# A change to a kernel

A Trainium2 kernel in raw Bass. Each change is traced through the code before it is run; then its result is given, and at the end why.

## The kernel

This version passes the check below. Parts that the changes do not touch are left out, as marked.

~~~python
import math
from contextlib import ExitStack
import numpy as np
import concourse.bass as bass
from concourse import mybir
N_SUBLAYERS = tuple(range(1, 13))
ALU = mybir.AluOpType
ACT = mybir.ActivationFunctionType
F32 = mybir.dt.float32
BF16 = mybir.dt.bfloat16
I32 = mybir.dt.int32
U8 = mybir.dt.uint8
U32 = mybir.dt.uint32
AX_X = mybir.AxisListType.X
B, S, D = 128, 64, 128
TOKENS = B * S
TILE = 128
TILES = TOKENS // TILE
CHUNK = 512
CHUNKS = TOKENS // CHUNK
PER = CHUNK // TILE
HEADS = 16
HD = D // HEADS
FF = 512
# ... lines 25 to 58 left out
def done(step, times=1, extra=0):
# ... lines 60 to 62 left out
def landed(step, dmas=1):
# ... lines 64 to 67 left out
        self.step, self.per, self.k = step, per, 0
    def next(self):
        self.k += 1
        assert self.k <= self.per
        return nth(self.step, self.per, self.k)
def run_loop(eng, per, count, body, first=2, last=1):
    turns = count // per
# ... lines 75 to 80 left out
class Net:
# ... lines 82 to 100 left out
    def load_stream(self, sp, hold_for_clearing=False):
        rows = self.dram["x"].rearrange("(t p) d -> p t d", p=128)
        first = 0
        for n, tiles in enumerate(LOAD_TILES):
            some, cols = slice(first, first + tiles), slice(TILE * first, TILE * (first + tiles))
# ... lines 106 to 108 left out
            sp.dma_start(self.x_tok[:, some, :], rows[:, some, :]).then_inc(self.tok_loaded[n], 16)
# ... lines 110 to 140 left out
def tile_cols(step, width=TILE):
    return bass.ds(step.n * width, width)
class Tail:
# ... lines 144 to 172 left out
    def inverse_std(self, pool, t):
        p = t.u % 2
        pool.wait_ge(self.moments, done(t))
        hold(pool)
        pool.tensor_scalar(self.ve[:, p, :], self.mv[:, p, 1:2], LN_EPS, None, ALU.add).then_inc(self.ve_done, 1)
        pool.wait_ge(self.ve_done, done(t))
        hold(pool)
        if t.shift(-2).exists:
            pool.wait_ge(self.normed, done(t.shift(-2)))
            hold(pool)
        pool.tensor_tensor(self.rstd[:, p, :], self.ve[:, p, :], self.net.minus_half[:, 0:1], ALU.pow)\
            .then_inc(self.rstd_done, 1)
# ... lines 185 to 194 left out
    def transpose(self, pe, t, bank):
        if self.final:
            return
        pe.wait_ge(self.normed, done(t))
        if t.shift(-1).exists:
            pe.wait_ge(self.xT_copied, done(t.shift(-1)))
        pe.transpose(bank, self.xn[:, t.u % 2, :], self.net.ident[:, :]).then_inc(self.xT_ready, 1)
    def copy_transposed(self, act, t, bank):
        if self.final:
            return
        act.wait_ge(self.xT_ready, done(t))
        if t.shift(-2).exists:
            act.wait_ge(self.stored[t.shift(-2).u % 2], landed(t.shift(-2), self.stores))
        act.activation(self.xT[:, t.u % 2, :], bank, ACT.Copy).then_inc(self.xT_copied, 1)
    def store(self, sp, t):
        p = t.u % 2
        sp.wait_ge(self.normed, done(t))
        hold(sp)
        if self.final:
            sp.dma_start(self.net.dram["out"][bass.ds(t.n * TILE, TILE), :], self.xn[:, p, :]).then_inc(self.stored[p], 16)
            return
        sp.dma_start(self.net.x_tok[:, bass.ds(t.n, 1), :], self.xn[:, p:p + 1, :]).then_inc(self.stored[p], 16)
        sp.wait_ge(self.xT_copied, done(t))
        hold(sp)
        sp.dma_start(self.net.x_T[:, tile_cols(t)], self.xT[:, p, :]).then_inc(self.stored[p], 16)
# ... lines 220 to 275 left out
class ChunkTail:
# ... lines 277 to 312 left out
    def inverse_std(self, pool, c):
        p = c.u % 2
        pool.wait_ge(self.moments_done, done(c))
        hold(pool)
        pool.tensor_scalar(self.ve[:, :], self.mv[:, p, :, 1], LN_EPS, None, ALU.add).then_inc(self.ve_done, 1)
        pool.wait_ge(self.ve_done, done(c))
        hold(pool)
        pool.tensor_tensor(self.rstd[:, p, :], self.ve[:, :], self.net.minus_half[:, 0:PER], ALU.pow)\
            .then_inc(self.rstd_done, 1)
        if self.on_act:
            pool.tensor_scalar(self.minus_mean[:, :], self.mv[:, p, :, 0], -1.0, None, ALU.mult).then_inc(self.mean_done, 1)
            pool.wait_ge(self.rstd_done, done(c))
            hold(pool)
            pool.wait_ge(self.mean_done, done(c))
            hold(pool)
            pool.tensor_tensor(self.shift[:, p, :], self.minus_mean[:, :], self.rstd[:, p, :], ALU.mult)\
                .then_inc(self.shift_done, 1)
# ... lines 330 to 353 left out
    def transpose(self, pe, c, bank):
        if self.final:
            return
        pe.wait_ge(self.normed, done(c))
        if c.shift(-1).exists:
            pe.wait_ge(self.xT_copied, done(c.shift(-1)))
        for k in range(PER):
            last = pe.transpose(bank[:, TILE * k:TILE * k + TILE], self.xn[:, c.u % 2, k, :], self.net.ident[:, :])
        last.then_inc(self.xT_ready, 1)
    def copy_transposed(self, act, c, bank):
        if self.final:
            return
        act.wait_ge(self.xT_ready, done(c))
        if c.shift(-2).exists:
            act.wait_ge(self.stored[c.shift(-2).u % 2], landed(c.shift(-2), self.stores))
        act.activation(self.xT[:, c.u % 2, :], bank[:, :], ACT.Copy).then_inc(self.xT_copied, 1)
    def store(self, sp, c):
        p = c.u % 2
        sp.wait_ge(self.normed, done(c))
        hold(sp)
        if self.final:
            out = self.net.dram["out"].rearrange("(t p) d -> p t d", p=TILE)
            sp.dma_start(out[:, bass.ds(c.n * PER, PER), :], self.xn[:, p, :, :]).then_inc(self.stored[p], 16)
            return
        sp.dma_start(self.net.x_tok[:, bass.ds(c.n * PER, PER), :], self.xn[:, p, :, :]).then_inc(self.stored[p], 16)
        sp.wait_ge(self.xT_copied, done(c))
        hold(sp)
        sp.dma_start(self.net.x_T[:, tile_cols(c, CHUNK)], self.xT[:, p, :]).then_inc(self.stored[p], 16)
# ... lines 382 to 400 left out
    def next(self):
        self.n += 1
        return self.n
def over(x, n):
    return x.rearrange("p (o e) -> p o e", o=1).to_broadcast([x.shape[0], n, x.shape[1]])
class RowTail:
# ... lines 407 to 433 left out
    def inverse_std(self, pool, c):
        p = c % 2
        pool.wait_ge(self.moments_done, c + 1)
        if c >= 2:
            pool.wait_ge(self.rstd_done, c - 1)
        pool.tensor_scalar(self.ve[:, p, :], self.mv[:, p, :, 1], LN_EPS, None, ALU.add).then_inc(self.ve_done, 1)
        pool.wait_ge(self.ve_done, c + 1)
        pool.tensor_tensor(self.rstd[:, p, :], self.ve[:, p, :], self.net.minus_half[:, 0:PER], ALU.pow)\
            .then_inc(self.rstd_done, 1)
        if self.on_act:
            if c >= 2:
                pool.wait_ge(self.shift_done, c - 1)
            pool.tensor_scalar(self.minus_mean[:, p, :], self.mv[:, p, :, 0], -1.0, None, ALU.mult).then_inc(self.mean_done, 1)
            pool.wait_ge(self.rstd_done, c + 1)
            pool.wait_ge(self.mean_done, c + 1)
            pool.tensor_tensor(self.shift[:, p, :], self.minus_mean[:, p, :], self.rstd[:, p, :], ALU.mult)\
                .then_inc(self.shift_done, 1)
# ... lines 451 to 472 left out
    def transpose(self, pe, c, bank):
        if self.final:
            return
        pe.wait_ge(self.normed, c + 1)
        if c >= 1:
            pe.wait_ge(self.xT_copied, c)
        for k in range(PER):
            last = pe.transpose(bank[:, TILE * k:TILE * k + TILE], self.net.x_tok[:, PER * c + k, :], self.net.ident[:, :])
        last.then_inc(self.xT_ready, 1)
    def copy_transposed(self, act, c, bank):
        if self.final:
            return
        act.wait_ge(self.xT_ready, c + 1)
        act.activation(self.net.x_T[:, CHUNK * c:CHUNK * c + CHUNK], bank[:, :], ACT.Copy).then_inc(self.xT_copied, 1)
    def store(self, sp, c):
        if not self.final:
            return
        sp.wait_ge(self.normed, c + 1)
        out = self.net.dram["out"].rearrange("(t p) d -> p t d", p=TILE)
        sp.dma_start(out[:, PER * c:PER * c + PER, :], self.xn[:, c % 2, :, :]).then_inc(self.stored[c % 2], 16)
# ... lines 493 to 496 left out
def slot_tiles(top, tiles):
    return top * tiles // (SLOT_TILE // TILE) + EXPERTS - 1
def moe(net, final, name, gate_w, experts, gelu, gate_b=None, top=1, sizes=(TILES,), hand_over=False):
    nc, dram = net.nc, net.dram
    E, SPAN = EXPERTS, SLOT_TILE // TILE
    parts = len(sizes)
    origin = [sum(sizes[:n]) for n in range(parts)]
    NTS = [slot_tiles(top, k) for k in sizes]
    reach = [sum(NTS[:n]) for n in range(parts + 1)]
    K, NT, J = max(sizes), max(NTS), sum(NTS)
    chunks = [list(range(o // PER, (o + k) // PER)) for o, k in zip(origin, sizes)]
    part_of = {c: n for n, some in enumerate(chunks) for c in some}
    tile_of = [(n, m) for n, count in enumerate(NTS) for m in range(count)]
# ... lines 510 to 517 left out
    gate_b_s = sub.row(gate_b, E) if gate_b is not None else None
    before = sub.load([128, 128], dram["c_before"])
    place = sub.load([128, E], dram["c_place"])
    start = sub.load([128, NT], dram["c_start"][:, 0:NT])
    restart = {k: sub.load([128, E, k], dram["c_restart"][:, :, 0:k]) for k in sorted(set(sizes))}
    yield
    with ExitStack() as kept, ExitStack() as ctx:
        sub.ctx = kept
        slots = sub.sb("slots", [128, parts, top, K], U32)
        weights = sub.sb("weights", [128, parts, top, K])
        y_in = sub.sb("token_y", [128, 2, PER, top, D])
        tail = RowTail(sub, final)
# ... lines 530 to 534 left out
        hot = sb("hot", [128, top, K, E])
        chosen = sb("chosen", wide) if top == 2 else hot[:, 0, :, :]
        rest = sb("rest", wide)
        best, first = sb("best", [128, K]), sb("first", [128, K])
# ... lines 539 to 541 left out
        slot_f = sb("slot_f", [128, top, K])
        exps = sb("exps", wide) if top == 1 else sb("exps", [128, K])
# ... lines 544 to 548 left out
        carry = sb("carry", [128, parts + 1, E])
        behind = sb("behind", [128, NT, E])
        expert_f, expert_of = sb("expert_f", [128, NT]), sb("expert_of", [128, parts, NT], I32)
# ... lines 552 to 559 left out
        route_bank, rank_bank, count_bank = bank("route_ps"), bank("rank_ps"), bank("count_ps")
# ... lines 561 to 564 left out
        scattered = [sem(f"rows_scattered{n}") for n in range(parts)]
        w_landed = [sem(f"expert_landed{n}") for n in range(RING)]
        downs_landed = sem("expert_down_landed")
        x_landed = [sem(f"slot_x_landed{n}") for n in range(XRING)]
        turned, turned_copied = sem("slot_x_turned"), sem("slot_xT_copied")
        hid_ready, hid_done = sem("hid_ready"), sem("hid_done")
        out_ready, out_done = sem("out_ready"), sem("out_done")
        y_stored = [sem(f"slot_y_stored{q}") for q in range(YRING)]
        gathered = [sem("token_y_landed_even"), sem("token_y_landed_odd")]
        half_summed = sem("half_summed")
# ... lines 575 to 586 stand in the diff
            if c >= 2:
                dve.wait_ge(tail.normed, c - 1)
            for r in range(top):
                if r:
                    dve.wait_ge(half_summed, c + 1)
                for k in range(PER):
                    t = PER * c + k - origin[part]
                    base_row = net.x_tok[:, PER * c + k, :] if r == 0 else tail.r[:, p, k, :]
                    last = dve.scalar_tensor_tensor(tail.r[:, p, k, :], y_in[:, p, k, r, :], weights[:, part, r, t:t + 1],
                                                    base_row, ALU.mult, ALU.add)
                last.then_inc(tail.summed if r == top - 1 else half_summed, 1)
            tail.moments(dve, c)
        def gather(pool, c, some):
            p, part = c % 2, part_of[c]
            if c == chunks[part][0] and 0 in some:
                for q in range(YRING):
                    pool.wait_ge(y_stored[q], 16 * ((reach[part + 1] + YRING - 1 - q) // YRING))
            if c >= 2 and 0 in some:
                pool.wait_ge(tail.summed, c - 1)
            for k in some:
                for r in range(top):
                    t = PER * c + k - origin[part]
                    pool.indirect_dma_start(y_in[:, p, k, r, :], None, slot_y[part][0:NTS[part] * SLOT_TILE, :],
                                            bass.IndirectOffsetOnAxis(slots[:, part, r, t:t + 1], 0))\
                        .then_inc(gathered[p], 16)
        with nc.Block() as block:
            @block.vector
            def _(dve):
# ... lines 615 to 617 left out
                def choose(part):
                    n = sizes[part]
                    dve.wait_ge(routed, part + 1)
                    got = route_bank[:, 0:n * E].rearrange("p (k e) -> p k e", k=n)
                    if part:
                        dve.wait_ge(exp_done, part)
                    if gate_b_s is not None:
# ... lines 625 to 632 left out
                    if top == 1:
# ... lines 634 to 638 left out
                    dve.tensor_reduce(first[:, 0:n], ties[:, 0:n, :], AX_X, ALU.min).then_inc(steps, 1)
# ... lines 640 to 642 left out
                    dve.tensor_tensor(hot[:, 0, 0:n, :], over(place[:, :], n), narrow(first[:, 0:n]), ALU.is_equal).then_inc(steps, 1)
                    dve.wait_ge(steps, count.next())
                    if top == 2:
# ... lines 646 to 663 left out
                def plan(part):
                    n, nt = sizes[part], NTS[part]
# ... lines 666 to 687 left out
                    if top == 1 and parts > 1:
# ... lines 689 to 695 left out
                    if top == 1:
# ... lines 697 to 711 left out
                    for r in range(top):
# ... lines 713 to 717 left out
                def weigh(part):
                    n = sizes[part]
                    dve.wait_ge(exp_done, part + 1)
                    if top == 2:
# ... lines 722 to 727 left out
                    if top == 2:
# ... lines 729 to 736 left out
                def evict(j):
# ... lines 738 to 741 left out
                    dve.tensor_tensor(y_out[:, q, :, :], out_bank[j % 2][:, 0:SLOT_TILE].rearrange("p (s d) -> p s d", s=SPAN),
                                      over(wall[:, j % RING, FF + FB:RW], SPAN), ALU.add)\
                        .then_inc(out_done, 1)
# ... lines 745 to 748 left out
                for part in range(parts):
# ... lines 750 to 752 left out
                for j in range(J):
                    evict(j)
                    if j in after_tile:
                        combine(dve, after_tile[j])
                    if j - 1 in after_tile:
                        tail.normalise(dve, after_tile[j - 1])
# ... lines 759 to 765 left out
            def _(sp):
# ... lines 767 to 772 left out
                def load_expert(j):
                    if j >= RING:
                        sp.wait_ge(out_done, j - RING + 1)
                    part, n = tile_of[j]
                    if n == 0:
                        sp.wait_ge(planned, 2 * part + 1)
                    e = sp.value_load(expert_of[0:1, part, n:n + 1], min_val=0, max_val=E - 1)
                    sp.dma_start(wall[:, j % RING:j % RING + 1, :].rearrange("p o w -> p (o w)"),
                                 experts[bass.ds(e, 1), :, 0:RW].rearrange("o p w -> p (o w)"))\
                        .then_inc(w_landed[j % RING], 16)
                def load_slots(j):
# ... lines 784 to 786 left out
                    if n == 0:
                        sp.wait_ge(scattered[part], 16 * top * sizes[part])
                    sp.dma_start(x_in[:, j % XRING, :, :], slot_x[part][SLOT_TILE * n:SLOT_TILE * n + SLOT_TILE, :]
                                 .rearrange("(s p) d -> p s d", p=128)).then_inc(x_landed[j % XRING], 16)
                def store_slots(j):
                    part, n = tile_of[j]
                    sp.wait_ge(out_done, j + 1)
                    sp.dma_start(slot_y[part][SLOT_TILE * n:SLOT_TILE * n + SLOT_TILE, :]
                                 .rearrange("(s p) d -> p s d", p=128), y_out[:, j % YRING, :, :])\
                        .then_inc(y_stored[j % YRING], 16)
                for j in range(5):
                    load_expert(j)
# ... lines 799 to 811 stand in the diff
            @block.tensor
            def _(pe):
                sub.await_weights(pe)
                net.await_constants(pe)
                def route(part):
                    net.await_columns(pe, part)
                    if part:
                        pe.wait_ge(steps, n_steps["logits", part - 1])
                    for t in range(sizes[part]):
                        n = origin[part] + t
                        for b in range(2):
                            lane = slice(S * b, S * b + S)
                            last = pe.matmul(route_bank[lane, E * t:E * t + E], net.x_T[:, TILE * n + S * b:TILE * n + S * b + S],
                                             gate_s[:, :], start=True, stop=True)
                    last.then_inc(routed, 1)
                def count(part):
# ... lines 828 to 830 left out
                    n = sizes[part] * E
                    m = (hot[:, 0, 0:sizes[part], :] if top == 1 else chosen[:, 0:sizes[part], :]).rearrange("p k e -> p (k e)")
# ... lines 833 to 835 left out
                def turn(m):
                    if m >= 1:
                        pe.wait_ge(turned_copied, m)
                    for j in range(2 * m, min(2 * m + 2, J)):
# ... lines 840 to 844 left out
                def hidden(j):
                    pe.wait_ge(w_landed[j % RING], 16 * (j // RING + 1))
                    pe.wait_ge(turned_copied, j // 2 + 1)
                    if j == 1:
                        pe.wait_ge(steps, n_steps["rank", parts - 1])
# ... lines 850 to 863 left out
                def output(j):
# ... lines 865 to 867 left out
                    if j >= 2:
                        pe.wait_ge(out_done, j - 1)
# ... lines 870 to 877 left out
                for part in range(parts):
                    route(part)
                    count(part)
                turn(0)
                hidden(0)
                hidden(1)
                turn(1)
                for j in range(J):
                    if j % 2 == 0 and j + 4 < J:
                        turn(j // 2 + 2)
# ... lines 888 to 895 stand in the diff
            def _(act):
                if net.at == 0:
                    net.await_columns(act, 0)
                    net.clear_slots(act, 0)
                sub.await_weights(act)
                for part in range(parts):
                    act.wait_ge(steps, n_steps["exp", part])
                    if top == 2:
                        act.activation(exps[:, 0:sizes[part]], second[:, 0:sizes[part]], ACT.Exp).then_inc(exp_done, 1)
                    else:
                        act.activation(exps[:, 0:sizes[part], :], shifted[:, 0:sizes[part], :], ACT.Exp).then_inc(exp_done, 1)
                    if net.at == 0 and part + 1 < parts:
                        net.await_columns(act, part + 1)
                        net.clear_slots(act, part + 1)
                def copy_turned(m):
# ... lines 911 to 913 left out
                    n = SLOT_TILE * min(2, J - 2 * m)
# ... lines 915 to 922 left out
                                       bias=wall[:, j % RING, FF + b:FF + b + 1]).then_inc(hid_done, 1)
                copy_turned(0)
                activate(0)
                activate(1)
                copy_turned(1)
                for j in range(J):
                    if j % 2 == 0 and j + 4 < J:
# ... lines 930 to 1008 stand in the diff
class Tile:
    def __init__(self, c, k):
        self.c, self.k = c, k
        self.p = k % 2
    def shift(self, d):
        q, k = divmod(self.k + d, PER)
        return Tile(self.c.shift(q) if q else self.c, k)
# ... lines 1016 to 1020 left out
    def nth(self, times=1, m=None):
        return nth(self.c, PER * times, self.k * times + (times if m is None else m))
def attention(net, final, name, wq, wk, wv, dv=HD, bq=None, bk=None, bv=None, wo=None, bo=None,
# ... lines 1024 to 1027 left out
    diff = lambdas is not None
    late = 1 if diff else 0
    V_AT = PER - VP if lambdas is not None else PER - 1 - VP
# ... lines 1031 to 1033 left out
    for r, w in enumerate(wk if isinstance(wk, list) else []):
# ... lines 1035 to 1038 left out
    for r, w in enumerate(wv):
        sub.loads.append((wv_s[:, r, :] if len(w.shape) == 2 else wv_s[:, r, :].rearrange("p (k d) -> p k d", k=8), w))
    column = "(p o) -> p o"
    bq_s = sub.load([128, 1], bq.rearrange(column, o=1)) if bq is not None else None
    bk_s = sub.load([128, 1], bk.rearrange(column, o=1)) if bk is not None else None
    wo_s = sub.load([128, 128], wo) if wo is not None else None
    bv_s = sub.load([128, 1], bv.rearrange(column, o=1)) if wo is not None and bv is not None else None
    row = bo if wo is not None else bv
    row_s = sub.row(row, D) if row is not None else None
# ... lines 1048 to 1059 left out
    if diff:
        lam_in = sub.weight([128, 4, HD])
        for k, v in enumerate(lambdas):
            sub.loads.append((lam_in[:, k, :], v.rearrange("(o n) -> o n", o=1).to_broadcast([128, HD])))
    yield
    with ExitStack() as ctx:
# ... lines 1066 to 1079 left out
        x_res = sb("x_res", [128, 2, PER, D]) if row is not None else x_in
        q_T, k_T = sb("q_T", [128, 2, CHUNK]), sb("k_T", [128, 2, CHUNK])
        parts = sb("qk_parts", [128, 4, CHUNK]) if rope else None
# ... lines 1083 to 1096 left out
        tail = ChunkTail(sub, final, on_act=on_act)
# ... lines 1098 to 1115 left out
        first = Tile(first_chunks()[0], 0)
# ... lines 1117 to 1119 left out
        def chunk_turns(eng, body):
# ... lines 1121 to 1123 left out
            run_loop(eng, 2, CHUNKS, turn, first=2, last=1)
        with nc.Block() as block:
            @block.sync
            def _(sp):
# ... lines 1128 to 1148 left out
                def load_rows(c):
                    p = c.u % 2
                    if c.shift(-2).exists:
                        sp.wait_ge(biased if row is not None else tail.summed, done(c.shift(-2)))
                        hold(sp)
                    sp.dma_start(x_in[:, p, :, :], net.x_tok[:, bass.ds(c.n * PER, PER), :]).then_inc(rows_loaded[p], 16)
                def body(c):
# ... lines 1156 to 1159 left out
                    if c.shift(-2 - late).inside(CHUNKS):
                        tail.store(sp, c.shift(-2 - late))
# ... lines 1162 to 1167 left out
                for n in range(2 + late):
                    tail.store(sp, end.shift(n - 2 - late))
                tail.all_stored(sp)
            @block.tensor
            def _(pe):
# ... lines 1173 to 1175 left out
                def project(c, n):
# ... lines 1177 to 1187 left out
                    if n == 0:
                        if c.shift(-3 - late).inside(CHUNKS) and wo is not None:
# ... lines 1190 to 1194 left out
                def project_values(c, n):
# ... lines 1196 to 1203 left out
                    else:
                        pe.wait_ge(q_copied, done(c))
                        if wo is not None and c.shift(-2 - late).inside(CHUNKS):
# ... lines 1207 to 1291 left out
                def turn_rows(c):
                    if c.shift(3 + late).inside(CHUNKS) and not rope:
                        pe.wait_ge(v_copied, done(c.shift(3), 2 * VP))
                    elif wo is not None:
                        pe.wait_ge(oT_copied, done(c.shift(1) if c.shift(1).inside(CHUNKS) else c))
                    tail.transpose(pe, c, near)
                def body(c):
                    for k in range(PER):
# ... lines 1300 to 1307 left out
                        if k == 2 and wo is not None and c.shift(-1 - late).inside(CHUNKS):
# ... lines 1309 to 1332 left out
            def _(act):
# ... lines 1334 to 1350 left out
                def copy_values(c, n):
# ... lines 1352 to 1356 left out
                    for r in range(2):
                        half = slice(64 * r, 64 * r + 64)
# ... lines 1359 to 1385 left out
                def body(c):
                    for k in range(PER):
# ... lines 1388 to 1395 left out
                        if k == 2 and wo is not None and c.shift(-1 - late).inside(CHUNKS):
                            copy_output(c.shift(-1 - late))
                        if k == 3 and rope and c.shift(-2 - late).inside(CHUNKS):
                            tail.copy_transposed(act, c.shift(-2 - late), near)
# ... lines 1400 to 1406 left out
                        if k == 3 and not rope and c.shift(-2 - late).inside(CHUNKS):
                            tail.copy_transposed(act, c.shift(-2 - late), near)
                if not rope:
                    copy_projected(first.c)
                for n in range(VP):
                    copy_values(first.c, n)
                for g in range(2):
                    exponentials(first, g)
# ... lines 1415 to 1417 left out
                for n in range(late + 1):
                    if wo is not None:
# ... lines 1420 to 1422 left out
                    tail.copy_transposed(act, last.c.shift(n - late - 1), near)
                if on_act:
                    tail.normalise_act(act, last.c)
                tail.copy_transposed(act, last.c, near)
            @block.vector
            def _(dve):
# ... lines 1429 to 1446 left out
                def rope_products(c, n):
                    for j, (ready, src) in enumerate(((q_ready, near), (k_ready, far))):
# ... lines 1449 to 1452 left out
                        dve.tensor_tensor(parts[:, a, :].rearrange("p (b s) -> p b s", s=S),
# ... lines 1454 to 1467 left out
                def heads_output(t):
                    dve.wait_ge(mixed, t.nth())
                    if diff:
# ... lines 1471 to 1478 left out
                        pairs = o_pairs[:, :, :].rearrange("p (k r) d -> p k r d", r=2)
# ... lines 1480 to 1482 left out
                        dve.scalar_tensor_tensor(o_diff[:, t.c.u % 2, t.k, :].rearrange("p (k d) -> p k d", k=8), pairs[:, :, 1, :],
                                                 neg_lam[:, 1:2], pairs[:, :, 0, :], ALU.mult, ALU.add).then_inc(o_ready, 1)
# ... lines 1485 to 1488 left out
                    if t.c.shift(-2).exists:
                        if wo is not None:
# ... lines 1491 to 1504 left out
                def residual(c):
                    p = c.u % 2
                    if wo is not None:
# ... lines 1508 to 1510 left out
                    if row is not None:
# ... lines 1512 to 1516 left out
                    y = per_tile(far[:, :]) if wo is not None else o_heads[:, p, :, :]
# ... lines 1518 to 1535 left out
                if rope:
                    for n in range(QK):
                        rope_products(first.c, n)
                shift_scores(first)
# ... lines 1540 to 1550 left out
            def _(pool):
# ... lines 1552 to 1574 left out
                def add_rope(c):
# ... lines 1576 to 1581 left out
                    pool.tensor_tensor(q_T[:, p, :], parts[:, 0, :], parts[:, 2, :], ALU.add).then_inc(q_copied, 1)
                    pool.tensor_tensor(k_T[:, p, :], parts[:, 1, :], parts[:, 3, :], ALU.add).then_inc(k_copied, 1)
# ... lines 1584 to 1604 left out
                def inverse_rms(c, h):
                    keep = (1.0 - LAMBDA_INIT) ** 2
                    half = slice(16 * h, 16 * h + 16)
# ... lines 1608 to 1620 left out
                    pool.tensor_tensor(rms_inv[:, half], ms_eps[:, half], minus_half[:, half], ALU.pow).then_inc(rms_done, 1)
# ... lines 1622 to 1630 left out
                def body(c):
                    for k in range(PER):
# ... lines 1633 to 1646 left out
                        if k == 1 and c.shift(-2 - late).inside(CHUNKS):
                            tail.inverse_std(pool, c.shift(-2 - late))
                        if k == 3 and row is not None and c.shift(-late).inside(CHUNKS):
                            bias_residual(c.shift(-late))
                if moving_mask:
                    make_mask(first.c)
                if rope:
                    add_rope(first.c)
                spread_keys(first)
                spread_keys(first.shift(1))
                chunk_turns(pool, body)
                if late and row is not None:
# ... lines 1659 to 1662 left out
                for n in range(2 + late):
# ... lines 1664 to 1667 left out
                    tail.inverse_std(pool, last.c.shift(n - 1 - late))
# ... lines 1669 to 1675 left out
            if 0 <= i - lag < CHUNKS:
                stage(i - lag)
def finish(sub, sp, tail):
    for c in range(CHUNKS):
        tail.store(sp, c)
    tail.all_stored(sp)
class Late:
    def __init__(self, tail, first, vector, tensor, scalar, gpsimd):
# ... lines 1684 to 1690 stand in the diff
        self.vector, self.sync, self.tensor, self.scalar, self.gpsimd = vector, sync, tensor, scalar, gpsimd
def stores(sp, tail):
    return [(0, lambda c: tail.store(sp, c))]
def chained(net, sublayers, offset, giver=None):
    if giver:
        next(giver)
    for sublayer in sublayers:
        next(sublayer)
    yield
    late = next(giver) if giver else None
# ... lines 1701 to 1708 left out
    def joined(first, second):
        return first + [(lag + offset, stage) for lag, stage in second]
    with net.nc.Block() as block:
# ... lines 1712 to 1715 left out
        def _(sp):
            if subs[0] is net.sublayers[0]:
# ... lines 1718 to 1723 left out
            if subs[-1] is not net.sublayers[-1]:
                net.sublayers[net.sublayers.index(subs[-1]) + 1].start_loads(sp)
# ... lines 1726 to 1742 left out
def single_head(net, final, name):
# ... lines 1744 to 1751 left out
    before = yield
    with ExitStack() as ctx:
# ... lines 1754 to 1764 left out
        tail = RowTail(sub, final, on_act=True)
# ... lines 1766 to 1779 left out
        def tensor(pe):
            sub.await_weights(pe)
            def project(c):
                if before and c >= before.first:
# ... lines 1784 to 1828 left out
        def scalar(act):
# ... lines 1830 to 1849 left out
            def exponentials(c):
# ... lines 1851 to 1854 left out
                for b in range(2):
                    half = slice(S * b, S * b + S)
                    act.activation(probs[half, c % 2, :, half], shifted[half, c % 2, :, :], ACT.Exp, scale=scale)\
                        .then_inc(exped, 1)
            return [(-2, copy_projected), (0, copy_turned), (-1, exponentials), (2, lambda c: tail.normalise_act(act, c)),
                    (3, lambda c: tail.copy_transposed(act, c, xT_bank))]
# ... lines 1861 to 1893 left out
        def gpsimd(pool):
            pool.memset(probs[:, :, :, :], 0.0).then_inc(cleared, 1)
            sub.await_weights(pool)
            def bias_residual(c):
                if before and c >= before.first:
# ... lines 1899 to 1903 left out
            return [(0, bias_residual), (1, lambda c: tail.inverse_std(pool, c))]
# ... lines 1905 to 1908 left out
def ternary_ffn(net, final, name):
# ... lines 1910 to 1916 left out
    before = yield
    with ExitStack() as ctx:
# ... lines 1919 to 1921 left out
        above, below, step = (sb(f"{what}", [128, 2, FF]) for what in ("above", "below", "step"))
        lane_sum, mean, half = sb("lane_sum", [128, 2]), sb("mean", [128, 2]), sb("half", [128, 2, 2])
        hid = sb("hid", [128, 2, FB, CHUNK])
        x_res = sb("x_res", [128, 2, PER, D])
        tail = RowTail(sub, final)
# ... lines 1927 to 1991 left out
        def vector(dve):
            flat = [w_s[0][:, :], w_s[1][:, :, :].rearrange("p b d -> p (b d)")]
            def compare(r):
                dve.tensor_scalar(above[:, r, :], flat[r], half[:, r, 0:1], None, ALU.is_gt).then_inc(bounds, 1)
                dve.tensor_scalar(below[:, r, :], flat[r], half[:, r, 1:2], None, ALU.is_lt).then_inc(bounds, 1)
            def difference(r):
                dve.wait_ge(bounds, 2 * r + 2)
                dve.tensor_tensor(step[:, r, :], above[:, r, :], below[:, r, :], ALU.subtract).then_inc(stepped, 1)
            def round_off(r):
                dve.wait_ge(stepped, r + 1)
                dve.tensor_tensor(above[:, r, :], step[:, r, :], flat[r], ALU.subtract).then_inc(leftover, 1)
                dve.wait_ge(leftover, r + 1)
                dve.tensor_tensor(tern[r][:, :], above[:, r, :], flat[r], ALU.add).then_inc(tern_ready, 1)
            def prepare(c):
# ... lines 2006 to 2010 left out
                if c == 3:
# ... lines 2012 to 2015 left out
                    dve.tensor_scalar(half[:, :, 0], mean[:, :], 0.5, None, ALU.mult).then_inc(half_done, 1)
                    dve.tensor_scalar(half[:, :, 1], mean[:, :], -0.5, None, ALU.mult).then_inc(half_done, 1)
# ... lines 2018 to 2042 left out
def gated_scan(net, final, name):
# ... lines 2044 to 2047 left out
    before = yield
    with ExitStack() as ctx:
# ... lines 2050 to 2056 left out
        tail = RowTail(sub, final, on_act=True)
# ... lines 2058 to 2068 left out
        gated, restarted, scanned, out_done = sem("gate_ready"), sem("gate_restarted"), sem("scan_done"), sem("out_done")
# ... lines 2070 to 2072 left out
        def tensor(pe):
# ... lines 2074 to 2082 left out
            def project(c):
# ... lines 2084 to 2086 left out
                if c >= 2:
                    pe.wait_ge(out_done, c - 1)
# ... lines 2089 to 2100 left out
            def turn_out(c):
                pe.wait_ge(out_done, c + 1)
# ... lines 2103 to 2139 left out
        def vector(dve):
# ... lines 2141 to 2148 left out
            def scan(c):
# ... lines 2150 to 2160 left out
                dve.tensor_tensor(out[:, p, :], q_bank[p][:, :], h[:, p, :], ALU.mult).then_inc(out_done, 1)
# ... lines 2162 to 2186 left out
def moe_small(net, final, name, w_up, w_down):
    nc, dram = net.nc, net.dram
    E, H, PARTS = 32, 32, 2
    K = TILES // PARTS
    NT = K + E
    J = NT // 4
# ... lines 2193 to 2201 left out
    before = sub.load([128, 128], dram["c_before"])
# ... lines 2203 to 2206 left out
    with ExitStack() as ctx:
# ... lines 2208 to 2211 left out
        best, first = sb("best", [128, K]), sb("first", [128, K])
# ... lines 2213 to 2226 left out
        tail = RowTail(sub, final)
        out_banks = ctx.enter_context(nc.psum_tensor(f"{name}_out_ps", [128, 4, 512], F32))
        route_bank, count_bank = [out_banks[:, 0, :], out_banks[:, 1, :]], [out_banks[:, 2, :], out_banks[:, 3, :]]
# ... lines 2230 to 2240 left out
        out_ready, out_done = sem("out_ready"), sem("out_done")
# ... lines 2242 to 2246 left out
        late = list(range(PC, CHUNKS))
        with nc.Block() as block:
            @block.vector
            def _(dve):
                count = Count()
                def step(op):
                    op.then_inc(steps, 1)
                    dve.wait_ge(steps, count.next())
                def choose(part):
                    dve.wait_ge(routed, part + 1)
                    for h in range(2):
                        some = slice(h * K // 2, (h + 1) * K // 2)
# ... lines 2259 to 2270 left out
                def plan(part):
                    dve.wait_ge(ranked, part + 1)
                    for h in range(2):
                        some = slice(h * K // 2, (h + 1) * K // 2)
# ... lines 2275 to 2286 left out
                    for h in range(2):
                        some = slice(h * K // 2, (h + 1) * K // 2)
# ... lines 2289 to 2299 left out
                def evict(j):
# ... lines 2301 to 2304 left out
                    dve.tensor_copy(y_out[:, q, :, :], out_banks[:, :, 0:D]).then_inc(out_done, 1)
# ... lines 2306 to 2330 left out
            def load_expert(eng, j, g):
                part, n = divmod(j, J)
                at = 4 * n + g
                if j >= RING:
                    eng.wait_ge(out_ready, j - RING + 1)
                if n == 0:
                    eng.wait_ge(planned, 2 * part + 2)
                e = eng.value_load(expert_of[0:1, part, at:at + 1], min_val=0, max_val=E - 1)
                eng.dma_start(up[:, j % RING, g, :], w_up[bass.ds(e, 1), :, :].rearrange("o p h -> p (o h)"))\
                    .then_inc(w_landed[j % RING], 16)
                eng.dma_start(down[H * g:H * g + H, j % RING, :], w_down[bass.ds(e, 1), :, :].rearrange("o p w -> p (o w)"))\
                    .then_inc(w_landed[j % RING], 16)
            @block.sync
            def _(sp):
# ... lines 2345 to 2354 left out
                def store_slots(j):
                    part, n = divmod(j, J)
                    sp.wait_ge(out_done, j + 1)
# ... lines 2358 to 2378 left out
            def _(pe):
# ... lines 2380 to 2418 left out
                def output(j):
                    if j >= 1:
                        pe.wait_ge(out_done, j)
# ... lines 2422 to 2474 left out
            def _(pool):
                for n in range(2):
                    pool.wait_ge(net.cleared[1 + n], 16)
                for part in range(PARTS):
                    pool.wait_ge(planned, 2 * part + 1)
                    for t in range(K):
                        if part and t:
                            pool.wait_ge(out_done, J * (part - 1) + 1 + t * (J - 6) // K)
                        pool.indirect_dma_start(slot_x[part][:, :], bass.IndirectOffsetOnAxis(slots[:, part, t:t + 1], 0),
                                                net.x_tok[:, part * K + t, :], None).then_inc(scattered[part], 16)
                def gather(c):
                    p, part = c % 2, c // PC
                    if c % PC == 0:
                        for q in range(2):
                            pool.wait_ge(y_stored[q], 16 * (((part + 1) * J + 1 - q) // 2))
                    if c >= 2:
                        pool.wait_ge(tail.summed, c - 1)
                    for k in range(PER):
                        t = PER * (c % PC) + k
                        pool.indirect_dma_start(y_in[:, p, k, :], None, slot_y[part][0:NT * TILE, :],
                                                bass.IndirectOffsetOnAxis(slots[:, part, t:t + 1], 0)).then_inc(gathered[p], 16)
# ... lines 2496 to 2501 left out
def conv_moe(net, final, name):
    nc, dram = net.nc, net.dram
    E, K, HID = EXPERTS, 3, 32
# ... lines 2505 to 2528 left out
    before = yield
    with ExitStack() as ctx:
# ... lines 2531 to 2539 left out
        index = sb("index", [128, PER, 2])
        hot, both, apart = sb("hot", [128, 2, PER, E]), sb("both", wide), sb("apart", wide)
# ... lines 2542 to 2551 left out
        tail = RowTail(sub, final)
        minus_mean, shift_by = sb("minus_mean", [128, PER]), sb("minus_mean_rstd", [128, 2, PER])
        pw_bank, route_bank = bank("pw"), bank("route")
# ... lines 2555 to 2567 left out
        def vector(dve):
# ... lines 2569 to 2586 left out
            def rank(c):
# ... lines 2588 to 2605 left out
                dve.tensor_copy(index[:, :, :], index8[:, :, 0:2]).then_inc(r_steps, 1)
                dve.wait_ge(r_steps, count.next())
            def mix_two(c):
# ... lines 2609 to 2615 left out
                dve.tensor_tensor(apart[:, :, :], hot[:, 1, :, :], hot[:, 0, :, :], ALU.subtract).then_inc(r_steps, 1)
# ... lines 2617 to 2619 left out
                dve.tensor_tensor(lean[:, :, :], apart[:, :, :], spread_last(tilt[:, :], E), ALU.mult).then_inc(r_steps, 1)
# ... lines 2621 to 2832 left out
        def gpsimd(pool):
# ... lines 2834 to 2863 left out
            def inverse_std(c):
                tail.inverse_std(pool, c)
                if c >= 1:
                    pool.wait_ge(shift_done, c)
                pool.tensor_scalar(minus_mean[:, :], tail.mv[:, c % 2, :, 0], -1.0, None, ALU.mult).then_inc(mean_done, 1)
                pool.wait_ge(mean_done, c + 1)
                pool.wait_ge(tail.rstd_done, c + 1)
                if c >= 2:
                    pool.wait_ge(tail.normed, c - 1)
                pool.tensor_tensor(shift_by[:, c % 2, :], minus_mean[:, :], tail.rstd[:, c % 2, :], ALU.mult)\
                    .then_inc(shift_done, 1)
# ... lines 2875 to 2879 left out
def constants():
# ... lines 2881 to 2900 left out
    parts = [cos * length * root, cos / length, sin * sign * length * root, sin * sign / length]
# ... lines 2902 to 2999 left out
def kernel(**inputs):
# ... lines 3001 to 3043 left out
    for what in ("slot_x", "slot_y"):
        dram[what] = [nc.dram_tensor(f"{what}{n}", (tiles * SLOT_TILE, D), F32).ap() for n, tiles in enumerate(SLOT_TILES)]
# ... lines 3046 to 3049 left out
~~~

## The check

Each version is built for the chip and then run in the instruction-level simulator with its race detector on. The run must end, and the outputs must be finite and agree with the reference within bounds. A version can fail by a data race, a semaphore race, a deadlock, NaN or inf, wrong values, a read of memory that it has not written, or a refusal by the build. The simulator fills memory that was never written with NaN and refuses most reads of bytes that still belong to an earlier tile.

## Change 1, to the kernel above

~~~diff
--- before.py
+++ after.py
@@ -575,12 +575,13 @@
         n_steps = {}
         def due(c):
             part = part_of[c]
-            if part == parts - 1:
-                return None
-            return reach[part + 1] + 3 + chunks[part].index(c) * (NTS[part + 1] - 4) // len(chunks[part])
-        after_tile = {due(c): c for c in range(CHUNKS) if due(c) is not None}
-        last_chunks = chunks[-1]
-        late = [] if hand_over else last_chunks
+            settle, apart = DUE[part]
+            return reach[part + 1] + settle + apart * chunks[part].index(c)
+        DUE = ((14, 4), (4, 3)) if top == 2 else ((3, 3), (3, 2))
+        FIRST = next(c for c in chunks[1] + [chunks[2][0]] if c in chunks[2] or due(c) > J - 4)
+        held = range(FIRST, CHUNKS)
+        after_tile = {due(c): c for c in range(FIRST)}
+        late = [] if hand_over else held
         def combine(dve, c):
             p, part = c % 2, part_of[c]
             dve.wait_ge(gathered[p], 16 * PER * top * (c // 2 + 1))
@@ -799,13 +800,13 @@
                 for j in range(8):
                     load_slots(j)
                 for j in range(J):
+                    if j + 5 < J:
+                        load_expert(j + 5)
                     if j + 8 < J:
                         load_slots(j + 8)
-                    if j + 5 < J:
-                        load_expert(j + 5)
                     store_slots(j)
-                    if j - 2 in after_tile:
-                        tail.store(sp, after_tile[j - 2])
+                    if j - 3 in after_tile:
+                        tail.store(sp, after_tile[j - 3])
                 for c in late:
                     tail.store(sp, c)
                 tail.all_stored(sp)
@@ -888,8 +889,8 @@
                     if j + 2 < J:
                         hidden(j + 2)
                     output(j)
-                    if j - 2 in after_tile:
-                        tail.transpose(pe, after_tile[j - 2], route_bank)
+                    if j - 3 in after_tile:
+                        tail.transpose(pe, after_tile[j - 3], route_bank)
                 for c in late:
                     tail.transpose(pe, c, route_bank)
             @block.scalar
@@ -930,79 +931,68 @@
                         copy_turned(j // 2 + 2)
                     if j + 2 < J:
                         activate(j + 2)
-                    if j - 2 in after_tile:
-                        tail.copy_transposed(act, after_tile[j - 2], route_bank)
+                    if j - 3 in after_tile:
+                        tail.copy_transposed(act, after_tile[j - 3], route_bank)
                 for c in late:
                     tail.copy_transposed(act, c, route_bank)
             @block.gpsimd
             def _(pool):
-                def scatter(part, some):
-                    pairs = top * sizes[part]
-                    for n in some:
+                def scatter(part):
+                    for n in range(top * sizes[part]):
                         t, r = divmod(n, top)
-                        if part and n % 2 == 0 and n:
-                            pool.wait_ge(out_done, reach[part - 1] + n * (NTS[part - 1] - 6) // pairs)
                         pool.indirect_dma_start(slot_x[part][:, :],
                                                 bass.IndirectOffsetOnAxis(slots[:, part, r, t:t + 1], 0),
                                                 net.x_tok[:, origin[part] + t, :], None).then_inc(scattered[part], 16)
-                def finish_chunk(c):
-                    if c == chunks[part_of[c]][0]:
-                        gather(pool, c, range(PER))
-                    if c + 1 < CHUNKS and part_of[c + 1] == part_of[c]:
-                        gather(pool, c + 1, range(PER))
-                    tail.inverse_std(pool, c)
                 for part in range(parts):
                     pool.wait_ge(net.cleared[part], 16)
                     net.await_rows(pool, part)
                     pool.wait_ge(planned, 2 * part + 2)
-                    pairs = top * sizes[part]
-                    if part < 2:
-                        scatter(part, range(pairs))
-                        continue
-                    turns = len(chunks[part - 2])
-                    for n, c in enumerate(chunks[part - 2]):
-                        finish_chunk(c)
-                        scatter(part, range(pairs * n // turns, pairs * (n + 1) // turns))
-                for some in chunks[max(parts - 2, 0):]:
-                    for c in some:
-                        if not hand_over or c not in last_chunks:
-                            finish_chunk(c)
+                    scatter(part)
+                gather(pool, 0, range(PER))
+                for c in range(FIRST):
+                    before = PER - 1 if part_of[c] == part_of[c + 1] else 0
+                    gather(pool, c + 1, range(before))
+                    tail.inverse_std(pool, c)
+                    gather(pool, c + 1, range(before, PER))
+                for c in late:
+                    if c + 1 < CHUNKS:
+                        gather(pool, c + 1, range(PER))
+                    tail.inverse_std(pool, c)
         if not hand_over:
             return
         ctx.close()
-        FIRST = last_chunks[0]
         def late_gpsimd(pool):
             def rows(c):
-                m, third = divmod(c, 3)
-                if m < len(last_chunks):
-                    gather(pool, FIRST + m, ((0, 1), (2,), (3,))[third])
+                m, half = divmod(c, 2)
+                if 1 <= m < len(held):
+                    gather(pool, FIRST + m, ((0, 1), (2, 3))[half])
             def inverse_std(c):
-                m, third = divmod(c, 3)
-                if third == 0 and m < len(last_chunks):
+                m, half = divmod(c, 2)
+                if half == 0 and m < len(held):
                     tail.inverse_std(pool, FIRST + m)
             return [(-5, rows), (-1, inverse_std)]
         def late_vector(dve):
             def weighted_sum(c):
-                m, third = divmod(c, 3)
-                if third == 0 and m < len(last_chunks):
+                m, half = divmod(c, 2)
+                if half == 0 and m < len(held):
                     combine(dve, FIRST + m)
             def normalise(c):
-                m, third = divmod(c, 3)
-                if third == 0 and m < len(last_chunks):
+                m, half = divmod(c, 2)
+                if half == 0 and m < len(held):
                     tail.normalise(dve, FIRST + m)
             return [(-2, weighted_sum), (0, normalise)]
         def late_tensor(pe, bank, host):
             def transpose(c):
-                m, third = divmod(c, 3)
-                if third == 0 and m < len(last_chunks):
-                    if m:
+                m, half = divmod(c, 2)
+                if half == 0 and m < len(held):
+                    if c >= 3:
                         pe.wait_ge(host.xT_copied, c - 2)
                     tail.transpose(pe, FIRST + m, bank)
             return [(0, transpose)]
         def late_scalar(act, bank):
             def copy(c):
-                m, third = divmod(c, 3)
-                if third == 0 and m < len(last_chunks):
+                m, half = divmod(c, 2)
+                if half == 0 and m < len(held):
                     tail.copy_transposed(act, FIRST + m, bank)
             return [(0, copy)]
         yield Late(tail, FIRST, late_vector, late_tensor, late_scalar, late_gpsimd)
@@ -1684,7 +1674,7 @@
         self.tail, self.first = tail, first
         self.vector, self.tensor, self.scalar, self.gpsimd = vector, tensor, scalar, gpsimd
     def copied_by(self, step):
-        return self.first + min(CHUNKS - self.first, max(0, (step + 2) // 3))
+        return self.first + min(CHUNKS - self.first, max(0, (step + 1) // 2))
 class Flow:
     def __init__(self, sub, tail, vector, sync, tensor, scalar, gpsimd, part):
         self.sub, self.tail, self.part = sub, tail, part
~~~

### Trace

1. The hunks in order.
 - `due`, `DUE`, `FIRST`, `held`, `after_tile`, `late`: which tile each token chunk is combined after, and which chunks are held back.
 - SP loop: `load_expert(j + 5)` moves ahead of `load_slots(j + 8)`; the `tail.store` lag goes from 2 to 3.
 - PE and ACT loops: `tail.transpose` and `tail.copy_transposed` on `route_bank` go from lag 2 to lag 3.
 - Pool: the scatter loses its `out_done` wait, all parts are scattered first, and gathers into `y_in` and `inverse_std` are re-interleaved.
 - Late stages: one chunk per two host steps instead of three; `rows` skips m = 0.
 - `copied_by`: ceil(step/3) becomes ceil(step/2).

2. Names and indices. `due` reads `DUE`, assigned before its first call. `DUE` has two entries. `FIRST` tests `c in chunks[2]` before calling `due`, so part 2 never indexes it, and `after_tile` covers `range(FIRST)`, parts 0 and 1 only. `chunks[2]` needs three parts. The calls are left out, but `moe_small` waits on `net.cleared[1 + n]` for n up to 1 and the scatter uses `net.cleared[part]`, which fits three parts. `last_chunks` disappears; every printed use is replaced.

3. Could a chunk fall past the loop? Lag 3 needs due + 3 ≤ J - 1, so due ≤ J - 4. `FIRST` is the first chunk of part 1 with `due(c) > J - 4`, or part 2's first. Since due rises inside part 1, every earlier part-1 chunk fits, and DVE's `normalise` at due + 1 fits too.

4. Could `after_tile` run out of chunk order or collide? Part 0's last is reach[1] + settle + apart·(n-1); part 1's first is reach[1] + NTS[1] + settle. For top 1 this needs 3(n0-1) < NTS[1]; for top 2, 14 + 4(n0-1) < NTS[1] + 4. The sizes and `EXPERTS` are left out. With, for example, 16, 28 and 20 tiles, SPAN 2 and 8 experts, top 2 gives NTS[1] = 35: part 0 is due at reach[1] + 14 to 26, part 1 from reach[1] + 39. Top 1 gives 3 to 12 against NTS[1] + 3 = 24. A larger first part could break top 2, but no printed line shows such a size, so this remains a risk only.

5. SP order. `load_expert(j + 5)` waits for `out_done` at j + 6 - RING and `planned`; `load_slots(j + 8)` waits for `scattered[part]` at a part's start. Both depend on tiles earlier than the ones they feed, provided the rings hold the already used prefetch. Does the swap close a loop? Scatters now depend only on `cleared`, rows and `planned`; the DVE loop `for part in range(parts)` precedes the evictions. Neither wait needs the other, so the order is free.

6. The removed scatter wait. `out_done` at `reach[part - 1] + ...` guarded a scatter into `slot_x[part]`, a separate DRAM tensor per part, while part - 1 was computed. Readers of `slot_x[part]` wait for `scattered[part]` at `16 * top * sizes[part]`, which is all of it. The other hazard is `normalise` writing `x_tok` in place while a scatter reads it: combine(c) requires `gathered`, which requires `y_stored` for the part, which requires `load_slots` after every scatter of that part. That chain orders the overwrite.

7. Pool gathers. `gather(pool, 0, range(PER))` waits for all part-0 `y_stored`. At c = 0, same part: before = 3; gather(1, 0..2), `inverse_std(0)`, gather(1, 3). At a boundary: before = 0; `range(0)` does nothing, `inverse_std(c)` runs, then the whole gather waits for the next part's stores. At c = 2, gather(3) waits `tail.summed` ≥ 2, so combine(1) has finished with `y_in[:, 1]`. At c = FIRST - 1 the two calls together gather FIRST completely. Every slot reuse has `0 in some` in its first call; the second call follows it on the Pool queue.
 Semaphore mixing on `gathered[p]`? Chunk c + 2's DMAs start only after combine(c), which waited for 16·PER·top·(c//2+1). The Trainium skill's DMA page warns that two DMAs sharing one semaphore can fill each other's count; here the full total of a chunk is awaited before the next on that parity begins, so no partial count can pass.

8. Main-loop deadlock. DVE at due(c) blocks in combine(c) for `gathered`. For a first chunk, due ≥ reach + 3, and SP needs `out_done` only up to reach to store tile reach - 1. Pool needs `moments` of c - 1, already issued by DVE at an earlier due. For a later chunk, the fourth gather follows `inverse_std(c)`, which needs `moments(c)` from the earlier combine. The cycle is absent. PE's transpose at due + 3 needs `normed` from DVE at due + 1, after evict(due + 1), whose PE output was issued at due + 1.

9. Late schedule, with i the host step. For m: rows at i = 2m - 5 and 2m - 4, combine 2m - 2, `inverse_std` 2m - 1, normalise, transpose and copy 2m. Rows wait `summed` of chunk FIRST + m - 2, whose combine sits at 2m - 6: earlier. Combine waits `normed` from normalise at 2m - 4: earlier. m = 0 has no rows because step 7 already gathered FIRST into `y_in`, which lives in `kept` and survives `ctx.close()`. m = 1 uses c = 2, 3: tiles (0, 1), then (2, 3), all four.
 Do 16 steps suffice? The old three-step rows could complete at most five chunks; the new form completes m up to 7, c = 15 being half 1.

10. Shared transpose bank. At c = 2 the new `if c >= 3` skips the host wait. `single_head` scalar copies at lag 3, so at i = 2 the host has copied no chunk; the only prior user is m = 0, and `tail.transpose` itself waits `self.xT_copied` ≥ FIRST + 1. At c = 4 the wait is `host.xT_copied` ≥ 2, chunks 0 and 1, the latter at i = 4, the same relation as the old c = 3 with ≥ 1. In the other direction, copies issued before step s are the even steps below s: s = 1 gives 1, s = 2 gives 1, s = 3 gives 2. `(step + 1) // 2` yields 1, 1, 2, capped at the held count. The host lines using `copied_by` are partly left out.

11. Can a host engine wait for a late chunk issued after it on the same queue? Host chunk FIRST + m at lag l is safe if FIRST + m + l > 2m, that is m < FIRST + l. With FIRST = 11 the last m is 4; faster than the old rate, so the host's margin grows unless many part-1 chunks are held.

12. Forecast: no fault follows from the printed lines. The riskiest new access is the gather of FIRST and its successors into `y_in` across the block boundary, closed by `pool.wait_ge(tail.summed, c - 1)` with `dve.wait_ge(gathered[p], ...)`. The residual risk is a deadlock if unseen sizes put the `after_tile` entries out of order.

Verdict before the run: it passes the check (chance of passing: 77 in 100).

### Result

The version passed the check. It also gave the right result on a Trainium2 chip.

## Why change 1 passed

A near version deadlocked:

~~~text
DeadlockException: Deadlock detected!
simulate(): machine quiescent with 10 timeline(s) still parked — deadlock:
  Core 0: DVE waits for PL, PL waits for SP, SP waits for DVE.
  The program has branches, so an instruction said to be still to come may never run.
  Core 0: DVE is stuck at I-546 (TensorScalarPtr, kernel.py:470): moe_first_ln_rstd_done (Sem128) is 3 and must be >= 4. PL I-8995 (TensorTensor, kernel.py:441) would add 1, but comes 16 instructions after I-8971, where PL is stuck; 12 more instructions would add to it.
[cut]
~~~

From that version to this one:

~~~diff
--- before.py
+++ after.py
@@ -951,7 +951,8 @@
                 gather(pool, 0, range(PER))
                 for c in range(FIRST):
-                    gather(pool, c + 1, range(PER - 1))
+                    before = PER - 1 if part_of[c] == part_of[c + 1] else 0
+                    gather(pool, c + 1, range(before))
                     tail.inverse_std(pool, c)
-                    gather(pool, c + 1, (PER - 1,))
+                    gather(pool, c + 1, range(before, PER))
                 for c in late:
                     if c + 1 < CHUNKS:
~~~

The weak point is a part boundary on the Pool queue. `gather` for the first chunk of a part waits on every `y_stored` of that part, so all its tiles must be evicted and stored. DVE needs `inverse_std` of the previous part's last chunk earlier: `tail.normalise` runs one tile after that chunk's `combine`, ahead of the next part's remaining `evict` calls.

The line `before = PER - 1 if part_of[c] == part_of[c + 1] else 0` makes the first gather empty at a boundary, so `inverse_std(c)` is issued before the long wait.

The near version always issued three gathers first. Its message has `moe_first_ln_rstd_done` at 3 with 4 needed, which is chunk 3, likely the last chunk of part 0. Pool is parked 16 instructions before the add, likely in the `y_stored` wait of chunk 4. SP waits for DVE, likely in `store_slots` on `out_done`. DVE waits for Pool, so the circle is closed. The count agrees: 3 done, 1 next and 12 more make 16, and `CHUNKS` is 8192 / 512 = 16.

The deciding rule comes from the code, each engine's queue being in order: no wait on later tiles may stand ahead of a result that DVE needs before it evicts them. The message confirms it.

The trace in hindsight. The forecast was right. Step 7 decided it: at a boundary "`range(0)` does nothing, `inverse_std(c)` runs, then the whole gather waits". Step 8 concluded "The cycle is absent" without following `normalise` of the boundary chunk, the very place where the near version stopped, and step 12 named a different access as riskiest.

Steps 4 and 11 used assumed sizes, step 2 inferred three parts, and step 10 took `single_head` as the host. The pass settles the doubt in steps 4 and 12 about `after_tile` order for the sizes run; the message's chunk 3 fits the assumed four chunks in part 0.

To carry over. When prefetch gathers are moved ahead of other work on one in-order queue, run the part boundary by hand: check whether the moved wait needs tiles that another engine can finish only after receiving the result now queued behind it.
